# Layer-normalised cross-attention and a quantized feed-forward block with low-rank updates

A Trainium2 kernel in raw Bass, and a series of changes to it. Each change is traced through the code, then its result is given.

Sixteen batches run in four groups of four: vector and pool normalise the rows, tensor projects and attends, and scalar and vector split each operand into a high and a low float32r part for the three products in `PASSES`. Pool stores the attention result to `y_mid`; its 1792 rows are then read back as 14 tiles of 128 rows, in three chunks of four and one of two, for the feed-forward part. The feed-forward weights are dequantized from `q_int` and `w_real`, get a low-rank product added, and stay on chip from the first chunk on. Sync issues the loads, and every order between engines comes from counted semaphores such as `norm`, `y_done`, `z_lo` and `hid_hi`.

## The inputs

The reference program's inputs, by name, type and shape:

~~~text
x: float32 [16, 112, 512]
ctx_2048: float32 [16, 375, 512]
mask_BxSxS2_ff0: float32 [16, 112, 375]
L0_xattn_Wq: float32 [512, 512]
L0_xattn_bq: float32 [512]
L0_xattn_Wk: float32 [512, 512]
L0_xattn_bk: float32 [512]
L0_xattn_Wv: float32 [512, 512]
L0_xattn_bv: float32 [512]
L0_ffn_w_up_q: int32 [2048, 512]
L0_ffn_w_up_scale: float32 [2048, 8]
L0_ffn_b_up: float32 [2048]
L0_ffn_w_up_lora_a: float32 [512, 16]
L0_ffn_w_up_lora_b: float32 [16, 2048]
L0_ffn_w_down_q: int32 [512, 2048]
L0_ffn_w_down_scale: float32 [512, 32]
L0_ffn_b_down: float32 [512]
L0_ffn_w_down_lora_a: float32 [2048, 16]
L0_ffn_w_down_lora_b: float32 [16, 512]
~~~

## The kernel

This version passes the check below. Parts that the changes do not touch are left out, as marked.

~~~python
from contextlib import ExitStack
import concourse.bass as bass
from concourse import mybir
ALU = mybir.AluOpType
ACT = mybir.ActivationFunctionType
F32 = mybir.dt.float32
F32R = mybir.dt.float32r
I32 = mybir.dt.int32
P = 128
B, S, E = 16, 112, 512
CTX = 263
KEYS = S + CTX
KPAD = KEYS + 1
VROWS = 3 * P - S
H, R = 2048, 16
KT_E = E // P
GB = 4
GS = GB * S
GROUPS = B // GB
HT = H // P
CHUNK = 512
TILES = B * S // P
CT = CHUNK // P
FULL = TILES // CT
REST = TILES - FULL * CT
EPS = 1e-5
SCALE = float(E) ** -0.5
ZERO_POINT = 7.5
EARLY = 2
PASSES = ((0, 0), (0, 1), (1, 0))
def build(nc, x, mask, ctx_k, ctx_v, w_qkv, b_qk, b_v, up_q, up_s, b_up, down_q, down_s, b_down,
          lora, y_mid, y_mid_rows, out):
    with ExitStack() as ctx:
        base = nc.sbuf_base
        class Map:
            def __init__(self, at):
                self.at = at
# ... lines 38 to 91 left out
        m = Map(phase_at)
        q_int = m.sb("q_int", [P, 2, 2, E], I32)
        w_real = m.sb("w_real", [P, 2, 2, E], F32)
        up_w = [[m.sb(f"up_w{n}_{h}", [P, KT_E, P], F32R) for h in range(2)] for n in range(EARLY)]
        down_w = [[m.sb(f"down_w{n}_{h}", [P, E], F32R) for h in range(2)] for n in range(EARLY)]
        assert m.at <= rows_at
        m = Map(rows_at)
# ... lines 99 to 101 left out
        assert m.at <= rest_at - 4 * GB * E
        y_in = Map(rest_at - 4 * GB * E).sb("y_in", [P, CT, E], F32)
        m = Map(rest_at)
        hid_high.append(m.sb("hid_high1", [P, CHUNK], F32R))
        hid_low = [m.sb(f"hid_low{n}", [P, CHUNK], F32R) for n in range(2)]
        hidT = [hid_high, hid_low]
        for n in range(EARLY, HT):
            up_w.append([m.sb(f"up_w{n}_{h}", [P, KT_E, P], F32R) for h in range(2)])
            down_w.append([m.sb(f"down_w{n}_{h}", [P, E], F32R) for h in range(2)])
        assert m.at <= nc.sbuf_usable_end, m.at
        ps = ctx.enter_context(nc.psum_tensor("ps", [P, 8, 512], F32))
        QK, LN_T, V_NEW, SCORES, P_T, AV = 0, 2, 3, 4, 5, 6
        LORA_UP, LORA_DOWN, HID, ACC = 0, 1, 3, (5, 6, 7, 2)
        Z_FIRST, Z_LATER = (7, 2), (0, 1)
        def sem(name):
            return ctx.enter_context(nc.semaphore(name))
        s_x = [sem(f"s_x{n}") for n in range(GB)]
        s_xres = [sem(f"s_xres{n}") for n in range(2)]
        s_kctx = [sem(f"s_kctx{n}") for n in range(GB)]
        s_vctx = [sem(f"s_vctx{n}") for n in range(2)]
        s_mask = [sem(f"s_mask{n}") for n in range(2)]
        s_wk = [sem(f"s_wk{n}") for n in range(KT_E)]
        s_w = {n: sem(f"s_w{n}") for n in (0, 2)}
# ... lines 125 to 192 left out
        LAST = GROUPS - 1
        def groups(eng, body):
            body(0, True, False)
            with eng.Fori(1, LAST) as g:
                body(g, False, False)
            body(LAST, False, True)
        def chunks(eng, body):
            body(0, CT, CT, True)
            with eng.Fori(1, FULL - 1) as c:
                body(c, CT, CT, False)
            body(FULL - 1, CT, REST, False)
            body(FULL, REST, 0, False)
        UP_A, UP_B, DOWN_A, DOWN_B = 0, E, E + H, E + 2 * H
        @block.sync
        def _(sp):
            def load_x(b, slot):
                sp.dma_start(x_in[0:S, slot, :], x[b]).then_inc(s_x[slot], 16)
            def load_mask(b, slot):
                sp.dma_start(mask_sb[0:S, slot, 0:KEYS], mask[b]).then_inc(s_mask[slot], 16)
            def load_k(b, i):
                sp.dma_start(k_raw[:, i, :, S:KEYS], ctx_k[b]).then_inc(s_kctx[i], 16)
            def load_v(b, slot):
                sp.dma_start(v_raw[S:P, slot, 0, :], ctx_v[b, 0:P - S, :]).then_inc(s_vctx[slot], 16)
                sp.dma_start(v_raw[:, slot, 1:3, :],
                             ctx_v[b, P - S:VROWS, :].rearrange("(t p) e -> p t e", p=P)).then_inc(s_vctx[slot], 16)
            def load_res(b, slot):
                sp.dma_start(x_res[0:S, slot, :], x[b]).then_inc(s_xres[slot], 16)
            load_x(0, 0)
            for k in range(KT_E):
                cols = slice(k * E, (k + 1) * E)
                sp.dma_start(w_stage[:, 1, cols], w_qkv[1, :, cols]).then_inc(s_wk[k], 16)
                if k == 0:
                    for b in range(1, GB):
                        load_x(b, b)
            sp.dma_start(bqk_col[:], b_qk).then_inc(s_bias, 16)
            sp.dma_start(w_stage[:, 0, :], w_qkv[0]).then_inc(s_w[0], 16)
            sp.dma_start(bup_col[:], b_up).then_inc(s_bias, 16)
            sp.dma_start(bv_row[:], b_v.partition_broadcast(P)).then_inc(s_bias, 16)
            sp.dma_start(bdown_row[:], b_down.partition_broadcast(P)).then_inc(s_bias, 16)
            sp.dma_start(w_stage[:, 2, :], w_qkv[2]).then_inc(s_w[2], 16)
            load_k(0, 0)
            sp.wait_ge(lora_zero, 1)
            for quadrant in range(4):
                sp.dma_start(lora_raw[quadrant * 32:quadrant * 32 + R, :], lora).then_inc(s_lora_in, 16)
            load_mask(0, 0)
            for i in range(1, GB):
                load_k(i, i)
            for i in range(GB):
                sp.wait_ge(norm, i + 1)
                load_x(GB + i, i)
            sp.wait_ge(lora_lo, 2)
            for b in range(2):
                load_v(b, b)
            def group(g, first, last):
                for i in range(0 if first else GB):
                    if not last:
                        sp.wait_ge(norm, g * GB + i + 1)
                        load_x(g * GB + GB + i, i)
                    else:
                        if i == 0:
                            sp.wait_ge(s_ymid[0], 16 * ((CHUNK - 1) // S // 2 + 1))
                            sp.wait_ge(s_ymid[1], 16 * (((CHUNK - 1) // S + 1) // 2))
                            sp.wait_ge(norm, B)
                        load_y(i, i)
                for i in range(GB):
                    b = g * GB + i
                    if not (first and i < 2):
                        sp.wait_ge(y_done, b - 1)
                    load_res(b, i % 2)
                    if not (first and i < 2):
                        sp.wait_ge(v_lo, b - 1)
                        load_v(b, i % 2)
                    if not (last and i == GB - 1):
                        if not (first and i == 0):
                            sp.wait_ge(maxed, b)
                        load_mask(b + 1, (i + 1) % 2)
                    if not (first and i == 0) and not (last and i > 0):
                        sp.wait_ge(k_lo, b)
                        load_k(b + GB - 1, (i - 1) % GB)
                    if last and i < EARLY:
                        if i == 0:
                            sp.wait_ge(qproj, GROUPS * KT_E)
                        load_w(i)
            def load_y(t, slot):
                sp.dma_start(y_in[:, slot, :], y_mid_rows[bass.ts(t, P), :]).then_inc(s_y[slot], 16)
            def load_w(n):
                k = n % 2
                sp.dma_start(q_int[:, k, 0, :], up_q[n]).then_inc(s_q[k], 16)
                sp.dma_start(q_int[:, k, 1, :], down_q[n]).then_inc(s_q[k], 16)
                for half in range(2):
                    rows = slice(half * (P // 2), (half + 1) * (P // 2))
                    sp.dma_start(w_real[rows, k, 0, :], up_s[half, n].partition_broadcast(P // 2)).then_inc(s_q[k], 16)
                    sp.dma_start(w_real[rows, k, 1, :], down_s[half, n].partition_broadcast(P // 2)).then_inc(s_q[k], 16)
            groups(sp, group)
            def next_rows(c, following):
                for j in range(following):
                    sp.wait_ge(z_t, c * CT + j + 1)
                    load_y(c * CT + CT + j, j)
            for n in range(EARLY, HT):
                if n == 4:
                    for k in range(2):
                        sp.wait_ge(s_ymid[k], 16 * (B // 2))
                    next_rows(0, CT)
                sp.wait_ge(up_lo, n - 1)
                sp.wait_ge(down_lo, n - 1)
                load_w(n)
            def chunk(c, tiles, following, first):
                if first:
                    sp.wait_ge(lora_up_done, HT)
                    sp.wait_ge(lora_down_done, HT)
                else:
                    next_rows(c, following)
                for j in range(tiles):
                    if not first:
                        sp.wait_ge(s_out[j], 16 * c)
                    sp.dma_start(y_res[:, j, :], y_mid_rows[bass.ts(c * CT + j, P), :]).then_inc(s_res[j], 16)
# ... lines 309 to 312 left out
        def _(pool):
            pool.memset(ident[:], 0.0).then_inc(const_step, 1)
            pool.memset(minus_half[:], -0.5).then_inc(const_step, 1)
            pool.wait_ge(const_step, 2)
            pool.affine_select(out=ident[:], in_=ident[:], compare_op=ALU.not_equal, fill=1.0, base=0,
                               pattern=[[-1, P]], channel_multiplier=1).then_inc(const_ready, 1)
            pool.memset(lora_raw[:], 0.0).then_inc(lora_zero, 1)
            pool.memset(k_raw[:, :, :, KEYS:KPAD], 0.0).then_inc(pads, 1)
            pool.memset(probs[:, :, KEYS:3 * P], 0.0).then_inc(pads, 1)
            def inv_root(n, slot, rows):
                pool.wait_ge(stats, n + 1)
                pool.tensor_tensor(rstd[0:rows, slot, :], var_eps[0:rows, slot, :], minus_half[0:rows, :],
                                   ALU.pow).then_inc(root, 1)
            for b in range(GB):
                inv_root(b, b % 2, S)
            def store_mid(b, slot):
                pool.wait_ge(y_done, b + 1)
                pool.dma_start(y_mid[b], y_out[0:S, slot, :]).then_inc(s_ymid[slot], 16)
            def group(g, first, last):
                if not first:
                    store_mid(g * GB - 2, 0)
                for i in range(GB):
                    if i == 2 and not first:
                        store_mid(g * GB - 1, 1)
                    inv_root(g * GB + GB + i, i % 2, P if last else S)
                for i in range(GB - 2):
                    store_mid(g * GB + i, i % 2)
            groups(pool, group)
            store_mid(B - 2, 0)
            store_mid(B - 1, 1)
            def chunk(c, tiles, following, first):
                for j in range(following):
                    inv_root(c * CT + (B + CT + j), j % 2, P)
                for j in range(tiles):
                    pool.wait_ge(s_res[j], 16 * c + 16)
                    pool.tensor_tensor(y_res[:, j, :], y_res[:, j, :], bdown_row[:], ALU.add).then_inc(res_ready, 1)
                for j in range(tiles):
                    pool.wait_ge(out_done, c * CT + j + 1)
                    pool.dma_start(out[bass.ts(c * CT + j, P), :], y_res[:, j, :]).then_inc(s_out[j], 16)
            chunks(pool, chunk)
        @block.scalar
        def _(act):
            def w_high(which):
                act.wait_ge(s_w[which], 16)
                high = wv_split[0][:] if which == 2 else qk_split[0][:, which, :, :]
                act.activation(high.rearrange("p k f -> p (k f)"), w_stage[:, which, :],
                               ACT.Copy, scale=SCALE if which == 0 else 1.0).then_inc(w_hi, 1)
            def xt_evacuate(b, i):
                act.wait_ge(xt_t, b + 1)
                act.activation(xT_next[:, :, i * S:(i + 1) * S],
                               ps[:, LN_T, 0:KT_E * S].rearrange("p (k s) -> p k s", k=KT_E),
                               ACT.Copy).then_inc(xt_evac, 1)
            def v_high(b, half_b, slot):
# ... lines 366 to 369 left out
            def v_high_first():
                act.wait_ge(v_evac, 1)
                act.wait_ge(s_vctx[0], 32)
                act.activation(v_split[0][:], v_raw[:, 0, :, :], ACT.Copy).then_inc(v_hi, 1)
# ... lines 374 to 393 left out
            def group(g, first, last):
                for k in range(KT_E):
                    if first and k == 0:
                        act.wait_ge(xt_evac, GB)
                    elif k == 0:
                        act.wait_ge(xt_evac, g * GB + GB)
                        act.wait_ge(vproj, g * GB)
                    act.activation(xT[0][:, k, :], xT_next[:, k, :], ACT.Copy).then_inc(xt_hi, 1)
                if not first:
                    v_high(g * GB - 1, g * 2 - 1, 1)
                    p_high(g * GB - 1, False)
                for f in range(KT_E):
                    if first and f < 2:
                        w_high(2 * f)
                    elif first:
                        if f == 2:
                            act.wait_ge(s_lora_in, 64)
                            act.wait_ge(wk_lo, KT_E)
                            act.wait_ge(w_lo, 2)
                        cols = slice((f - 2) * (E + H), (f - 1) * (E + H))
                        act.activation(lora_w[:, cols], lora_raw[:, cols], ACT.Copy).then_inc(lora_hi, 1)
                    if first and f == 0:
                        act.wait_ge(s_bias, 64)
                    act.wait_ge(kproj, g * KT_E + f + 1)
                    if not first:
                        act.wait_ge(k_lo, g * GB)
                    act.activation(k_raw[:, :, f, 0:S],
                                   ps[:, QK + f % 2, 0:GS].rearrange("p (b s) -> p b s", b=GB),
                                   ACT.Identity, bias=bqk_col[:, KT_E + f:KT_E + f + 1]).then_inc(k_evac, 1)
                k_high(g, 0, first)
                if first:
                    act.wait_ge(bq_ready, 1)
                for f in range(KT_E):
                    act.wait_ge(qproj, g * KT_E + f + 1)
                    act.activation(qT[0][:, f, :], ps[:, QK + f % 2, 0:GS], ACT.Identity,
                                   bias=bq_scaled[:, f:f + 1]).then_inc(q_hi, 1)
                    if not last:
                        if f == 0:
                            act.wait_ge(xt_lo, g * KT_E + KT_E)
                        xt_evacuate(g * GB + GB + f, f)
                for i in range(GB):
                    b = g * GB + i
                    if i == 1 and first:
                        v_high_first()
                        p_high(0, True)
                    elif i > 0:
                        v_high(b - 1, g * 2 + (i - 1) // 2, (i - 1) % 2)
                        p_high(b - 1, False)
                    if i < GB - 1:
                        k_high(g, i + 1, first)
                    act.wait_ge(soft, b + 1)
                    if not (first and i < 2):
                        act.wait_ge(p_t, b - 1)
                        act.wait_ge(inv, b - 1)
                    act.activation(probs[0:S, i % 2, 0:KEYS], logits[0:S, i % 2, 0:KEYS], ACT.Exp,
                                   bias=minus_max[0:S, i % 2, :],
                                   accum_out=row_sum[0:S, i % 2, :]).then_inc(exp_done, 1)
                    if last and 1 <= i <= EARLY:
                        up_high(i - 1)
                        down_high(i - 1)
            def z_high(t, j, banks):
                act.wait_ge(z_t, t + 1)
                act.activation(zT[0][:, :, j * P:(j + 1) * P],
                               ps[:, banks[j % 2], :].rearrange("p (k s) -> p k s", k=KT_E),
                               ACT.Copy).then_inc(z_hi, 1)
            def hidden(c, n, width, first):
                act.wait_ge(up_done, c * HT + n + 1)
                if not (first and n == 0):
                    act.wait_ge(hid_lo, c * HT + n)
                act.activation(hid_raw[:, 0:width], ps[:, HID + n % 2, 0:width], ACT.Relu,
                               bias=bup_col[:, n:n + 1]).then_inc(hid_real, 1)
                if not (first and n < 2):
                    act.wait_ge(down_done, c * HT + n - 1)
                act.activation(hidT[0][n % 2][:, 0:width], ps[:, HID + n % 2, 0:width], ACT.Relu,
                               bias=bup_col[:, n:n + 1]).then_inc(hid_hi, 1)
            def up_high(n):
                act.wait_ge(up_real, n + 1)
                act.activation(up_w[n][0][:].rearrange("p k h -> p (k h)"), w_real[:, n % 2, 0, :],
                               ACT.Copy).then_inc(up_hi, 1)
            def down_high(n):
                act.wait_ge(down_real, n + 1)
                act.activation(down_w[n][0][:], w_real[:, n % 2, 1, :], ACT.Copy).then_inc(down_hi, 1)
            groups(act, group)
            for j in range(2):
                z_high(j, j, Z_FIRST)
            p_high(B - 1, False)
            for j in range(2, CT):
                z_high(j, j, Z_FIRST)
            v_high(B - 1, B // 2 - 1, 1)
            def chunk(c, tiles, following, first):
                for n in range(HT):
                    if first and n + EARLY < HT:
                        if n == 1:
                            act.wait_ge(y_done, B)
                            for k in range(2):
                                act.wait_ge(s_ymid[k], 16 * (B // 2))
                        up_high(n + EARLY)
                    hidden(c, n, tiles * P, first)
                    if first and n + EARLY < HT:
                        down_high(n + EARLY)
                for j in range(following):
                    if j == 0:
                        act.wait_ge(up_done, c * HT + HT)
                    z_high(c * CT + CT + j, j, Z_LATER)
            chunks(act, chunk)
        @block.vector
        def _(dve):
            def ln_stats(n, src, slot, rows):
                dve.bn_stats(bn_raw[0:rows, slot, :], src).then_inc(stats_step, 1)
                dve.wait_ge(stats_step, 2 * n + 1)
                dve.memset(gate[:], 0.0)
                dve.bn_aggr(mean_var[0:rows, slot, :], bn_raw[0:rows, slot, :]).then_inc(stats_step, 1)
                dve.wait_ge(stats_step, 2 * n + 2)
                dve.tensor_scalar(var_eps[0:rows, slot, :], mean_var[0:rows, slot, 1:2], EPS, None,
                                  ALU.add).then_inc(stats, 1)
            def ln_apply(n, dst, src, slot, rows):
                dve.wait_ge(root, n + 1)
                dve.tensor_scalar(dst, src, mean_var[0:rows, slot, 0:1], rstd[0:rows, slot, :],
                                  ALU.subtract, ALU.mult).then_inc(norm, 1)
            def x_stats(g, i):
                dve.wait_ge(s_x[i], g * 16 + 16)
                ln_stats(g * GB + i, x_in[0:S, i, :], i % 2, S)
            def x_apply(b, i, fresh):
                if not fresh:
                    dve.wait_ge(xt_t, b - 1)
                ln_apply(b, x_norm[0:S, i % 2, :], x_in[0:S, i, :], i % 2, S)
            def w_low(which, n):
                dve.wait_ge(w_hi, n + 1)
                hi, lo = ((wv_split[h][:] if which == 2 else qk_split[h][:, which, :, :]).rearrange("p k f -> p (k f)")
                          for h in range(2))
                hi = hi.bitcast(F32)
                dve.scalar_tensor_tensor(lo, w_stage[:, which, :], SCALE if which == 0 else 1.0, hi,
                                         ALU.mult, ALU.subtract).then_inc(w_lo, 1)
            for b in range(0, GB, 2):
                x_stats(0, b)
# ... lines 529 to 535 left out
            def v_evacuate(b, slot, fresh):
                dve.wait_ge(vproj, b + 1)
                if not fresh:
                    dve.wait_ge(v_lo, b - 1)
                dve.tensor_tensor(v_raw[0:S, slot, 0, :], ps[0:S, V_NEW, :], bv_row[0:S, :],
                                  ALU.add).then_inc(v_evac, 1)
            def v_low(b, slot):
                dve.wait_ge(v_hi, b + 1)
# ... lines 544 to 550 left out
            def k_low(b, i):
                dve.wait_ge(k_hi, b + 1)
                dve.tensor_tensor(kT[1][:], k_raw[:, i, :, :], kT[0][:].bitcast(F32),
                                  ALU.subtract).then_inc(k_lo, 1)
            def softmax_shift(b, half_b, slot, fresh):
# ... lines 556 to 564 left out
                dve.tensor_scalar(minus_max[0:S, slot, :], row_max[0:S, slot, :], -1.0, None,
                                  ALU.mult).then_inc(soft, 1)
            def attended(b, half_b, slot, fresh):
                dve.wait_ge(exp_done, b + 1)
                dve.reciprocal(inv_sum[0:S, slot, :], row_sum[0:S, slot, :]).then_inc(inv, 1)
                dve.wait_ge(inv, b + 1)
                dve.wait_ge(av_done, b + 1)
                dve.wait_ge(s_xres[slot], half_b * 16 + 16)
                if not fresh:
                    dve.wait_ge(s_ymid[slot], half_b * 16)
                dve.scalar_tensor_tensor(y_out[0:S, slot, :], ps[0:S, AV, :], inv_sum[0:S, slot, :],
                                         x_res[0:S, slot, :], ALU.mult, ALU.add).then_inc(y_done, 1)
            def lora_low(half):
                dve.wait_ge(lora_hi, half + 1)
                a, b, na, nb = ((UP_A, UP_B, E, H), (DOWN_A, DOWN_B, H, E))[half]
                for at, rows, n in ((a, slice(64, 128), na), (b, slice(32, 64), nb), (b, slice(96, 128), nb)):
                    part = lora_w[rows, at:at + n]
                    low = dve.tensor_tensor(part, lora_raw[rows, at:at + n], part.bitcast(F32), ALU.subtract)
                low.then_inc(lora_lo, 1)
            def rows_stats(g, i, last):
                if last:
                    y_stats(i, 16, i % 2, i)
                else:
                    x_stats(g + 1, i)
            def rows_apply(g, i, last):
                if last:
                    y_apply(i, i % 2, i)
                else:
                    x_apply(g * GB + GB + i, i, False)
            def group(g, first, last):
                for k in range(KT_E):
                    dve.wait_ge(xt_hi, g * KT_E + k + 1)
                    dve.tensor_tensor(xT[1][:, k, :], xT_next[:, k, :], xT[0][:, k, :].bitcast(F32),
                                      ALU.subtract).then_inc(xt_lo, 1)
                if first:
                    w_low(0, 0)
                    w_low(2, 1)
                    dve.wait_ge(s_bias, 64)
                    dve.tensor_scalar(bq_scaled[:], bqk_col[:, 0:KT_E], SCALE, None, ALU.mult).then_inc(bq_ready, 1)
                else:
                    attended(g * GB - 2, g * 2 - 1, 0, False)
                    v_low(g * GB - 1, 1)
                    p_low(g * GB - 1)
                rows_stats(g, 0, last)
                rows_stats(g, 1, last)
                rows_apply(g, 0, last)
                rows_apply(g, 1, last)
                if first:
                    lora_low(0)
                else:
                    attended(g * GB - 1, g * 2 - 1, 1, False)
                k_low(g * GB, 0)
                rows_stats(g, 2, last)
                rows_stats(g, 3, last)
                for f in range(KT_E):
                    dve.wait_ge(q_hi, g * KT_E + f + 1)
                    dve.scalar_tensor_tensor(qT[1][:, f, :], ps[:, QK + f % 2, 0:GS], bq_scaled[:, f:f + 1],
                                             qT[0][:, f, :].bitcast(F32), ALU.add, ALU.subtract).then_inc(q_lo, 1)
                    if f < 2:
                        rows_apply(g, 2 + f, last)
                if first:
                    lora_low(1)
                for i in range(GB):
                    b = g * GB + i
                    if i > 0:
                        v_low(b - 1, (i - 1) % 2)
                        p_low(b - 1)
                    softmax_shift(b, g * 2 + i // 2, i % 2, first and i < 2)
                    if i < GB - 1:
                        k_low(b + 1, i + 1)
                    v_evacuate(b, i % 2, first and i < 2)
                    if 0 < i < GB - 1:
                        attended(b - 1, g * 2, i - 1, first)
                    if last and 1 <= i <= EARLY:
                        prepare(i - 1)
            def y_stats(t, c16, slot, j):
                dve.wait_ge(s_y[j], c16)
                ln_stats(t + B, y_in[:, j, :], slot, P)
            def y_apply(t, slot, j):
                ln_apply(t + B, y_in[:, j, :], y_in[:, j, :], slot, P)
            def z_low(t, j, banks):
                dve.wait_ge(z_hi, t + 1)
                dve.tensor_tensor(zT[1][:, :, j * P:(j + 1) * P],
                                  ps[:, banks[j % 2], :].rearrange("p (k s) -> p k s", k=KT_E),
                                  zT[0][:, :, j * P:(j + 1) * P].bitcast(F32), ALU.subtract).then_inc(z_lo, 1)
            def prepare(n):
                k = n % 2
                dve.wait_ge(s_q[k], 96 * (n // 2) + 96)
                for part, bank, step, real, product in ((0, LORA_UP, up_step, up_real, lora_up_done),
                                                        (1, LORA_DOWN, down_step, down_real, lora_down_done)):
                    w = w_real[:, k, part, :]
                    dve.scalar_tensor_tensor(w, q_int[:, k, part, :], -ZERO_POINT, w,
                                             ALU.add, ALU.mult).then_inc(step, 1)
                    dve.wait_ge(step, n + 1)
                    dve.wait_ge(product, n + 1)
                    dve.tensor_tensor(w, ps[:, bank, :], w, ALU.add).then_inc(real, 1)
                dve.wait_ge(up_hi, n + 1)
                dve.tensor_tensor(up_w[n][1][:].rearrange("p k h -> p (k h)"), w_real[:, k, 0, :],
                                  up_w[n][0][:].rearrange("p k h -> p (k h)").bitcast(F32),
                                  ALU.subtract).then_inc(up_lo, 1)
                dve.wait_ge(down_hi, n + 1)
                dve.tensor_tensor(down_w[n][1][:], w_real[:, k, 1, :], down_w[n][0][:].bitcast(F32),
                                  ALU.subtract).then_inc(down_lo, 1)
            groups(dve, group)
            for j in range(2):
                z_low(j, j, Z_FIRST)
            attended(B - 2, B // 2 - 1, 0, False)
            p_low(B - 1)
            for j in range(2, CT):
                z_low(j, j, Z_FIRST)
            v_low(B - 1, 1)
            def chunk(c, tiles, following, first):
                for n in range(HT):
                    if first and n + EARLY < HT:
                        prepare(n + EARLY)
                    if first and n == 0:
                        attended(B - 1, B // 2 - 1, 1, False)
                    if n % 2 == 0 and n >= HT // 2 and (n - HT // 2) // 2 < following:
                        j = (n - HT // 2) // 2
                        y_stats(c * CT + (CT + j), 16 * c + 32, j % 2, j)
                    dve.wait_ge(hid_hi, c * HT + n + 1)
                    if not (first and n < 2):
                        dve.wait_ge(down_done, c * HT + n - 1)
                    dve.tensor_tensor(hidT[1][n % 2][:, 0:tiles * P], hid_raw[:, 0:tiles * P],
                                      hidT[0][n % 2][:, 0:tiles * P].bitcast(F32), ALU.subtract).then_inc(hid_lo, 1)
                    if n % 2 == 0 and n >= HT // 2 and (n - HT // 2) // 2 < following:
                        j = (n - HT // 2) // 2
                        y_apply(c * CT + (CT + j), j % 2, j)
                for j in range(following):
                    z_low(c * CT + (CT + j), j, Z_LATER)
                for j in range(tiles):
                    dve.wait_ge(down_done, c * HT + HT)
                    dve.wait_ge(res_ready, c * CT + j + 1)
                    dve.tensor_tensor(y_res[:, j, :], ps[:, ACC[j], :], y_res[:, j, :], ALU.add).then_inc(out_done, 1)
            chunks(dve, chunk)
        @block.tensor
        def _(pe):
# ... lines 702 to 709 left out
            def x_transpose(b, slot, fresh):
                pe.wait_ge(norm, b + 1)
                if not fresh:
                    pe.wait_ge(xt_evac, b)
                for k in range(KT_E):
                    last = pe.transpose(ps[:, LN_T, k * S:(k + 1) * S], x_norm[0:S, slot, k * P:(k + 1) * P],
                                        ident[0:S, 0:S])
                last.then_inc(xt_t, 1)
            def p_transpose(b, slot, fresh):
# ... lines 719 to 726 left out
                last.then_inc(p_t, 1)
            def attend(b, fresh):
                pe.wait_ge(p_lo, b + 1)
                pe.wait_ge(v_lo, b + 1)
                if not fresh:
                    pe.wait_ge(y_done, b)
                product(ps[0:S, AV, :], lambda h, t: pT[h][:, t, :], lambda h, t: v_split[h][:, t, :], 3, av_done)
            pe.wait_ge(const_ready, 1)
            for b in range(GB):
                x_transpose(b, b % 2, b == 0)
            def group(g, first, last):
                for which, done in ((1, kproj), (0, qproj)):
                    if first and which == 0:
                        pe.wait_ge(w_lo, 1)
                    for f in range(KT_E):
                        if which == 1 and f < 2 and not first:
                            pe.wait_ge(q_lo, g * KT_E - 1 + f)
                        elif which == 1 and f >= 2:
                            pe.wait_ge(k_evac, g * KT_E + f - 1)
                        elif which == 0 and f < 2:
                            pe.wait_ge(k_evac, g * KT_E + f + 3)
                        elif which == 0:
                            pe.wait_ge(q_lo, g * KT_E + f - 1)
                        for k in range(KT_E):
                            if which == 1 and f == 0:
                                pe.wait_ge(xt_lo, g * KT_E + k + 1)
                                if first:
                                    pe.wait_ge(wk_lo, k + 1)
                            for a, b in PASSES:
                                mm = pe.matmul(ps[:, QK + f % 2, 0:GS],
                                               qk_split[a][:, which, k, f * P:(f + 1) * P], xT[b][:, k, :],
                                               start=(k == 0 and (a, b) == PASSES[0]),
                                               stop=(k == KT_E - 1 and (a, b) == PASSES[-1]))
                        mm.then_inc(done, 1)
                        if which == 0 and not last:
                            x_transpose(g * GB + GB + f, f % 2, False)
                    if which == 1 and not first:
                        attend(g * GB - 1, False)
                for i in range(GB):
                    b = g * GB + i
                    pe.wait_ge(k_lo, b + 1)
                    pe.wait_ge(q_lo, g * KT_E + KT_E)
                    if not (first and i == 0):
                        pe.wait_ge(maxed, b)
                    product(ps[0:S, SCORES, 0:KPAD], lambda h, k: qT[h][:, k, i * S:(i + 1) * S],
                            lambda h, k: kT[h][:, k, :], KT_E, scored)
                    if first and i == 0:
                        pe.wait_ge(w_lo, 2)
                    else:
                        pe.wait_ge(v_evac, b)
                    product(ps[0:S, V_NEW, :], lambda h, k: xT[h][:, k, i * S:(i + 1) * S],
                            lambda h, k: wv_split[h][:, k, :], KT_E, vproj)
                    if last and i == GB - 1:
                        for j in range(2):
                            z_transpose(j, j, True, Z_FIRST)
                    if i > 0:
                        attend(b - 1, first and i == 1)
                    p_transpose(b, i % 2, first and i == 0)
                    if last and 1 <= i <= EARLY:
                        lora_products(i - 1)
            def z_transpose(t, j, fresh, banks):
                pe.wait_ge(norm, t + B + 1)
                if not fresh:
                    pe.wait_ge(z_lo, t - 1)
                for k in range(KT_E):
                    last = pe.transpose(ps[:, banks[j % 2], k * P:(k + 1) * P], y_in[:, j, k * P:(k + 1) * P], ident[:])
                last.then_inc(z_t, 1)
            def lora_products(n):
                pe.wait_ge(q_lo, GROUPS * KT_E)
                if n > 0:
                    pe.wait_ge(up_real, n)
                for k in range(KT_E):
                    last = pe.matmul(ps[:, LORA_UP, k * P:(k + 1) * P], lora_w[:, UP_A + k * P:UP_A + (k + 1) * P],
                                     lora_w[:, UP_B + n * P:UP_B + (n + 1) * P], start=True, stop=True)
                last.then_inc(lora_up_done, 1)
                if n > 0:
                    pe.wait_ge(down_real, n)
                pe.matmul(ps[:, LORA_DOWN, :], lora_w[:, DOWN_A + n * P:DOWN_A + (n + 1) * P],
                          lora_w[:, DOWN_B:DOWN_B + E], start=True, stop=True).then_inc(lora_down_done, 1)
            def up(c, n, width, first):
                if first:
                    pe.wait_ge(up_lo, n + 1)
                if not (first and n < 2):
                    pe.wait_ge(hid_hi, c * HT + n - 1)
                product(ps[:, HID + n % 2, 0:width], lambda h, k: up_w[n][h][:, k, :],
                        lambda h, k: zT[h][:, k, 0:width], KT_E, up_done)
            def down(c, n, tiles, first):
                if first:
                    pe.wait_ge(down_lo, n + 1)
                pe.wait_ge(hid_lo, c * HT + n + 1)
                for j in range(tiles):
                    if n == 0 and not first:
                        pe.wait_ge(out_done, (c - 1) * CT + j + 1)
                    for a, b in PASSES:
                        mm = pe.matmul(ps[:, ACC[j], :], hidT[a][n % 2][:, j * P:(j + 1) * P], down_w[n][b][:],
                                       start=(n == 0 and (a, b) == PASSES[0]),
                                       stop=(n == HT - 1 and (a, b) == PASSES[-1]))
                mm.then_inc(down_done, 1)
            groups(pe, group)
            for j in range(2, CT):
                z_transpose(j, j, False, Z_FIRST)
            def chunk(c, tiles, following, first):
                for n in range(HT):
                    if first and n + EARLY < HT:
                        lora_products(n + EARLY)
                    if n == 0:
                        pe.wait_ge(z_lo, c * CT + tiles)
                    if first and n == 0:
                        pe.wait_ge(v_evac, B)
                    if first and n == 1:
                        pe.wait_ge(maxed, B)
                    up(c, n, tiles * P, first)
                    if first and n == 0:
                        attend(B - 1, False)
                    if first and n == 1:
                        pe.wait_ge(y_done, B)
                    if n > 0:
                        down(c, n - 1, tiles, first)
                if first:
                    pe.wait_ge(up_real, HT)
                    pe.wait_ge(down_real, HT)
                for j in range(min(2, following)):
                    z_transpose(c * CT + (CT + j), j, False, Z_LATER)
                down(c, HT - 1, tiles, first)
                for j in range(2, following):
                    z_transpose(c * CT + (CT + j), j, False, Z_LATER)
            chunks(pe, chunk)
def kernel(x, ctx_2048, mask_BxSxS2_ff0, L0_xattn_Wq, L0_xattn_bq, L0_xattn_Wk, L0_xattn_bk, L0_xattn_Wv,
           L0_xattn_bv, L0_ffn_w_up_q, L0_ffn_w_up_scale, L0_ffn_b_up, L0_ffn_w_up_lora_a, L0_ffn_w_up_lora_b,
           L0_ffn_w_down_q, L0_ffn_w_down_scale, L0_ffn_b_down, L0_ffn_w_down_lora_a, L0_ffn_w_down_lora_b):
    import concourse.bacc as bacc
    import numpy as np
    from concourse.bass_utils import run_bass_kernel_spmd
    x, ctx, mask = (np.asarray(a) for a in (x, ctx_2048, mask_BxSxS2_ff0))
    tail = ctx[:, :CTX]
    mask = np.concatenate([mask[:, :, CTX:], mask[:, :, :CTX]], axis=2)
    ctx_k = tail.reshape(B, CTX, KT_E, P).transpose(0, 3, 2, 1)
    ctx_v = np.zeros((B, VROWS, E), ctx.dtype)
    ctx_v[:, :CTX] = tail
    w_qkv = np.stack([np.asarray(w).reshape(E, KT_E, P).transpose(2, 1, 0).reshape(P, KT_E * E)
                      for w in (L0_xattn_Wq, L0_xattn_Wk, L0_xattn_Wv)])
    b_qk = np.concatenate([np.asarray(b).reshape(KT_E, P).T for b in (L0_xattn_bq, L0_xattn_bk)], axis=1)
    per = P // 64
    up_q = np.asarray(L0_ffn_w_up_q).reshape(HT, P, KT_E, P).transpose(0, 3, 2, 1).reshape(HT, P, E)
    up_s = np.asarray(L0_ffn_w_up_scale).reshape(HT, P, KT_E, per).transpose(3, 0, 2, 1).reshape(per, HT, E)
    down_q = np.asarray(L0_ffn_w_down_q).reshape(E, HT, P).transpose(1, 2, 0)
    down_s = np.asarray(L0_ffn_w_down_scale).reshape(E, HT, per).transpose(2, 1, 0)
    lora = np.concatenate([np.asarray(L0_ffn_w_up_lora_a).T, np.asarray(L0_ffn_w_up_lora_b),
                           np.asarray(L0_ffn_w_down_lora_a).T, np.asarray(L0_ffn_w_down_lora_b)], axis=1)
    arrays = {
        "x": x, "mask": mask, "ctx_k": ctx_k, "ctx_v": ctx_v, "w_qkv": w_qkv, "b_qk": b_qk,
        "b_v": np.asarray(L0_xattn_bv), "up_q": up_q, "up_s": up_s,
        "b_up": np.asarray(L0_ffn_b_up).reshape(HT, P).T, "down_q": down_q, "down_s": down_s,
        "b_down": np.asarray(L0_ffn_b_down), "lora": lora,
    }
    arrays = {f"in_{name}": np.ascontiguousarray(a) for name, a in arrays.items()}
    nc = bacc.Bacc("TRN2", target_bir_lowering=False, num_devices=1)
    args = {name[3:]: nc.dram_tensor(name, a.shape, mybir.dt.from_np(a.dtype), kind="ExternalInput").ap()
            for name, a in arrays.items()}
    y_mid = nc.dram_tensor("y_mid", (B, S, E), F32, kind="Internal").ap()
    out = nc.dram_tensor("out_0", (B * S, E), F32, kind="ExternalOutput").ap()
    build(nc, y_mid=y_mid, y_mid_rows=y_mid.rearrange("b s e -> (b s) e"), out=out, **args)
    result = run_bass_kernel_spmd(nc, [arrays], core_ids=[0])
    return result.results[0]["out_0"].reshape(B, S, E)
~~~

## The check

Each version is built for the chip and then run in the instruction-level simulator with its race detector on. The run must end, and the outputs must be finite and agree with the reference within bounds. A version can fail by a data race (a PSUM bank conflict among them), a semaphore race, a deadlock, NaN or inf, wrong values, a read of memory that it has not written, or a refusal by the build. The simulator fills memory that was never written with NaN and refuses most reads of bytes that still belong to an earlier tile.

## Change 1, to the kernel above

~~~diff
--- before.py
+++ after.py
@@ -237,14 +237,11 @@
             load_mask(0, 0)
             for i in range(1, GB):
                 load_k(i, i)
-            for i in range(GB):
-                sp.wait_ge(norm, i + 1)
-                load_x(GB + i, i)
             sp.wait_ge(lora_lo, 2)
             for b in range(2):
                 load_v(b, b)
             def group(g, first, last):
-                for i in range(0 if first else GB):
+                for i in range(GB):
                     if not last:
                         sp.wait_ge(norm, g * GB + i + 1)
                         load_x(g * GB + GB + i, i)
~~~

The change deletes the sync preamble's loop that reloads `x_in` for the second group, and lets the first `group` call issue those loads instead, after `wait_ge(lora_lo, 2)` and the first two `load_v` calls. Two things are to be checked: whether `lora_lo` can reach 2 without any `load_x` queued behind that wait, and whether each moved `load_x` overwrites its `x_in` slot only after `ln_apply` has read it.

`lora_low(0)` and `lora_low(1)` add one each to `lora_lo`, so a count of 2 needs both. In vector's first `group`, `lora_low(0)` stands after `rows_stats(g, 0, last)`, which calls `x_stats(1, 0)` and there waits for `s_x[0]` to reach `g * 16 + 16`, which is 32. Sync's preamble adds 16 through `load_x(0, 0)`. The next 16 come from `load_x(4, 0)`, which the diff puts into `group`, behind `sp.wait_ge(lora_lo, 2)`.

Sync therefore waits for two vector calls, and vector waits at 16 of 32 for a load that sync has not issued. Pool's `inv_root(4, 0, S)` needs `stats` 5 and tensor's `x_transpose(4, 0, False)` needs `norm` 5; both lie behind the same vector wait, so neither breaks the circle.

The guard of the moved loads is intact: with `g` = 0, `sp.wait_ge(norm, g * GB + i + 1)` asks for `i + 1`, and `norm` is raised by the `ln_apply` that reads `x_in[0:S, i, :]`. That order is safe but is never reached, and the kernel deadlocks.

Verdict: it deadlocks.

Result: the version deadlocked.

~~~text
DeadlockException: Deadlock detected!
simulate(): machine quiescent with 24 timeline(s) still parked — deadlock:
  core 0 I-1635: parked on SemWait { wait: SyncWait { sync_type: semaphore, id: 100, ant_name: Some("s_x0"), wait_mode: sem_ge_imm, wait_value: Some(32), wait_reg: None }, receive_overhead_ns: 7 }
  core 0 I-1637: parked on DeviceAcquire { device: Engine { engine: DVE, component: WAIT_STAGE }, role: OTHER, parts: DeviceParts { mask: 65535, mode: 0 } }
  core 0 I-1638: parked on DeviceAcquire { device: Engine { engine: DVE, component: WAIT_STAGE }, role: OTHER, parts: DeviceParts { mask: 65535, mode: 0 } }
  core 0 I-1640: parked on DeviceAcquire { device: Engine { engine: DVE, component: WAIT_STAGE }, role: OTHER, parts: DeviceParts { mask: 65535, mode: 0 } }
[cut]
~~~

## Change 2, to the kernel above

~~~diff
--- before.py
+++ after.py
@@ -653,11 +653,11 @@
                 for part, bank, step, real, product in ((0, LORA_UP, up_step, up_real, lora_up_done),
                                                         (1, LORA_DOWN, down_step, down_real, lora_down_done)):
                     w = w_real[:, k, part, :]
-                    dve.scalar_tensor_tensor(w, q_int[:, k, part, :], -ZERO_POINT, w,
-                                             ALU.add, ALU.mult).then_inc(step, 1)
                     dve.wait_ge(step, n + 1)
                     dve.wait_ge(product, n + 1)
                     dve.tensor_tensor(w, ps[:, bank, :], w, ALU.add).then_inc(real, 1)
+            def weights_low(n):
+                k = n % 2
                 dve.wait_ge(up_hi, n + 1)
                 dve.tensor_tensor(up_w[n][1][:].rearrange("p k h -> p (k h)"), w_real[:, k, 0, :],
                                   up_w[n][0][:].rearrange("p k h -> p (k h)").bitcast(F32),
~~~

The change takes the `scalar_tensor_tensor` that combines `q_int` with `w_real` out of `prepare`, and puts the subtractions that form the low weight parts under a new function, `weights_low`. Two things are to be checked: whether `up_step` and `down_step` still reach `n + 1` for the waits in `prepare`, and whether `up_lo` and `down_lo` still reach the counts that sync and tensor wait for.

In the kernel each `prepare(n)` runs `scalar_tensor_tensor` twice, and its `.then_inc(step, 1)` adds one to `up_step` and one to `down_step`. The diff deletes that instruction and keeps `dve.wait_ge(step, n + 1)`. The first call is `prepare(0)`, in the last group at `i` = 1. `load_w(0)` is six transfers, so `s_q[0]` reaches 96, and vector goes on to wait for `up_step` 1 with the count at 0.

Vector stops there just after the `attended` of batch 12, with `y_done` at 13 and `p_low(13)` still ahead. Scalar's `up_high(0)` waits for `up_real` 1, tensor's `attend(13, False)` for `p_lo` 14, sync's `load_res` of batch 15 and pool's store of batch 13 for `y_done` 14. All four need vector instructions behind its wait, so nothing moves.

`weights_low` holds the increments of `up_lo` and `down_lo`, and the diff adds no call to it. Sync's `sp.wait_ge(up_lo, n - 1)` and tensor's `pe.wait_ge(up_lo, n + 1)` would starve too. This second fault stands after each engine's `groups`, so the `up_step` wait is met first.

Verdict: it deadlocks.

Result: the version deadlocked.

~~~text
DeadlockException: Deadlock detected!
simulate(): machine quiescent with 7 timeline(s) still parked — deadlock:
  The program has branches, so an instruction said to be still to come may never run.
  Core 0: DVE is stuck at I-2098 (EventSemaphore, just before kernel.py:658): up_step (Sem184) is 0 and must be >= 1. Nothing found on this core adds to it.
  Core 0: PE is stuck at I-3520 (EventSemaphore, just before kernel.py:707): p_lo (Sem181) is 13 and must be >= 14. DVE I-2106 (TensorTensor, kernel.py:548) would add 1, but comes 5 instructions after I-2098, where DVE is stuck; 2 more instructions would add to it.
[cut]
~~~

## Change 3, to the kernel above

~~~diff
--- before.py
+++ after.py
@@ -112,7 +112,7 @@
         ps = ctx.enter_context(nc.psum_tensor("ps", [P, 8, 512], F32))
         QK, LN_T, V_NEW, SCORES, P_T, AV = 0, 2, 3, 4, 5, 6
         LORA_UP, LORA_DOWN, HID, ACC = 0, 1, 3, (5, 6, 7, 2)
-        Z_FIRST, Z_LATER = (7, 2), (0, 1)
+        Z_FIRST, Z_LATER = (7, 2, 7, 2), (0, 1, HID, 1)
         def sem(name):
             return ctx.enter_context(nc.semaphore(name))
         s_x = [sem(f"s_x{n}") for n in range(GB)]
@@ -289,7 +289,7 @@
                     sp.wait_ge(z_t, c * CT + j + 1)
                     load_y(c * CT + CT + j, j)
             for n in range(EARLY, HT):
-                if n == 4:
+                if n == 6:
                     for k in range(2):
                         sp.wait_ge(s_ymid[k], 16 * (B // 2))
                     next_rows(0, CT)
@@ -332,9 +332,9 @@
                 if not first:
                     store_mid(g * GB - 2, 0)
                 for i in range(GB):
-                    if i == 2 and not first:
-                        store_mid(g * GB - 1, 1)
                     inv_root(g * GB + GB + i, i % 2, P if last else S)
+                if not first:
+                    store_mid(g * GB - 1, 1)
                 for i in range(GB - 2):
                     store_mid(g * GB + i, i % 2)
             groups(pool, group)
~~~

The change lengthens `Z_FIRST` and `Z_LATER` to four entries, moves sync's `next_rows(0, CT)` from `n == 4` to `n == 6`, and puts pool's `store_mid(g * GB - 1, 1)` after all four `inv_root` calls. Two things are to be checked: whether all four `inv_root` calls can complete before that store is issued, and whether sync reaches `n == 6` without needing the rows `next_rows` loads.

`inv_root(n, ...)` waits for `stats` `n + 1`, and vector's four `rows_stats` calls stand ahead of its `for i in range(GB)` loop. Between the second and third stands `attended(g * GB - 1, g * 2 - 1, 1, False)`, which needs `16 * (2g - 1)` on `s_ymid[1]`. The odd batches up to `4g - 3` supply that, and pool stored them in earlier groups. The moved store, batch `4g - 1`, is first needed at `i` = 2, where `attended` asks for `32g` before rewriting slot 1 of `y_out`. All four roots come earlier, so they complete without it.

At `n` = 6 sync has issued `load_w(2)` to `load_w(5)`, and `n` = 5 asked for 4 on `up_lo` and `down_lo`: weights 0 to 3, ready by vector's chunk step 1. The rows are first awaited by `y_stats(4, 32, 0, 0)` at step 8. `next_rows` follows 128 on each `s_ymid`, due after step 0's `attended`, and needs `z_t` 4, from transposes ahead of tensor's chunks. `load_w(6)` is needed from step 4 only. The longer tuples are still indexed `banks[j % 2]`.

Verdict: it passes the check.

Result: the version passed the check.

## Change 4, on top of change 3

~~~diff
--- before.py
+++ after.py
@@ -454,7 +454,7 @@
             def z_high(t, j, banks):
                 act.wait_ge(z_t, t + 1)
                 act.activation(zT[0][:, :, j * P:(j + 1) * P],
-                               ps[:, banks[j % 2], :].rearrange("p (k s) -> p k s", k=KT_E),
+                               ps[:, banks[j], :].rearrange("p (k s) -> p k s", k=KT_E),
                                ACT.Copy).then_inc(z_hi, 1)
             def hidden(c, n, width, first):
                 act.wait_ge(up_done, c * HT + n + 1)
@@ -611,8 +611,6 @@
                 rows_apply(g, 1, last)
                 if first:
                     lora_low(0)
-                else:
-                    attended(g * GB - 1, g * 2 - 1, 1, False)
                 k_low(g * GB, 0)
                 rows_stats(g, 2, last)
                 rows_stats(g, 3, last)
@@ -624,6 +622,8 @@
                         rows_apply(g, 2 + f, last)
                 if first:
                     lora_low(1)
+                else:
+                    attended(g * GB - 1, g * 2 - 1, 1, False)
                 for i in range(GB):
                     b = g * GB + i
                     if i > 0:
@@ -635,8 +635,10 @@
                     v_evacuate(b, i % 2, first and i < 2)
                     if 0 < i < GB - 1:
                         attended(b - 1, g * 2, i - 1, first)
+                    if last and i > 1:
+                        weights_low(i - 2)
                     if last and 1 <= i <= EARLY:
-                        prepare(i - 1)
+                        real_weights(i - 1)
             def y_stats(t, c16, slot, j):
                 dve.wait_ge(s_y[j], c16)
                 ln_stats(t + B, y_in[:, j, :], slot, P)
@@ -645,19 +647,23 @@
             def z_low(t, j, banks):
                 dve.wait_ge(z_hi, t + 1)
                 dve.tensor_tensor(zT[1][:, :, j * P:(j + 1) * P],
-                                  ps[:, banks[j % 2], :].rearrange("p (k s) -> p k s", k=KT_E),
+                                  ps[:, banks[j], :].rearrange("p (k s) -> p k s", k=KT_E),
                                   zT[0][:, :, j * P:(j + 1) * P].bitcast(F32), ALU.subtract).then_inc(z_lo, 1)
-            def prepare(n):
+            def real_weights(n):
                 k = n % 2
                 dve.wait_ge(s_q[k], 96 * (n // 2) + 96)
+                for part, step in ((0, up_step), (1, down_step)):
+                    w = w_real[:, k, part, :]
+                    dve.scalar_tensor_tensor(w, q_int[:, k, part, :], -ZERO_POINT, w,
+                                             ALU.add, ALU.mult).then_inc(step, 1)
                 for part, bank, step, real, product in ((0, LORA_UP, up_step, up_real, lora_up_done),
                                                         (1, LORA_DOWN, down_step, down_real, lora_down_done)):
                     w = w_real[:, k, part, :]
-                    dve.scalar_tensor_tensor(w, q_int[:, k, part, :], -ZERO_POINT, w,
-                                             ALU.add, ALU.mult).then_inc(step, 1)
                     dve.wait_ge(step, n + 1)
                     dve.wait_ge(product, n + 1)
                     dve.tensor_tensor(w, ps[:, bank, :], w, ALU.add).then_inc(real, 1)
+            def weights_low(n):
+                k = n % 2
                 dve.wait_ge(up_hi, n + 1)
                 dve.tensor_tensor(up_w[n][1][:].rearrange("p k h -> p (k h)"), w_real[:, k, 0, :],
                                   up_w[n][0][:].rearrange("p k h -> p (k h)").bitcast(F32),
@@ -676,7 +682,8 @@
             def chunk(c, tiles, following, first):
                 for n in range(HT):
                     if first and n + EARLY < HT:
-                        prepare(n + EARLY)
+                        real_weights(n + EARLY)
+                        weights_low(n + EARLY)
                     if first and n == 0:
                         attended(B - 1, B // 2 - 1, 1, False)
                     if n % 2 == 0 and n >= HT // 2 and (n - HT // 2) // 2 < following:
@@ -760,8 +767,8 @@
                         mm.then_inc(done, 1)
                         if which == 0 and not last:
                             x_transpose(g * GB + GB + f, f % 2, False)
-                    if which == 1 and not first:
-                        attend(g * GB - 1, False)
+                if not first:
+                    attend(g * GB - 1, False)
                 for i in range(GB):
                     b = g * GB + i
                     pe.wait_ge(k_lo, b + 1)
@@ -789,7 +796,7 @@
                 if not fresh:
                     pe.wait_ge(z_lo, t - 1)
                 for k in range(KT_E):
-                    last = pe.transpose(ps[:, banks[j % 2], k * P:(k + 1) * P], y_in[:, j, k * P:(k + 1) * P], ident[:])
+                    last = pe.transpose(ps[:, banks[j], k * P:(k + 1) * P], y_in[:, j, k * P:(k + 1) * P], ident[:])
                 last.then_inc(z_t, 1)
             def lora_products(n):
                 pe.wait_ge(q_lo, GROUPS * KT_E)
@@ -835,21 +842,25 @@
                         pe.wait_ge(v_evac, B)
                     if first and n == 1:
                         pe.wait_ge(maxed, B)
+                    if n == HT - 1:
+                        if first:
+                            pe.wait_ge(up_real, HT)
+                            pe.wait_ge(down_real, HT)
+                        for j in range(min(2, following)):
+                            z_transpose(c * CT + (CT + j), j, False, Z_LATER)
                     up(c, n, tiles * P, first)
+                    if n == HT - 1 and following > 2:
+                        pe.wait_ge(hid_hi, c * HT + HT - 1)
+                        z_transpose(c * CT + (CT + 2), 2, True, Z_LATER)
                     if first and n == 0:
                         attend(B - 1, False)
                     if first and n == 1:
                         pe.wait_ge(y_done, B)
                     if n > 0:
                         down(c, n - 1, tiles, first)
-                if first:
-                    pe.wait_ge(up_real, HT)
-                    pe.wait_ge(down_real, HT)
-                for j in range(min(2, following)):
-                    z_transpose(c * CT + (CT + j), j, False, Z_LATER)
+                if following > 3:
+                    z_transpose(c * CT + (CT + 3), 3, False, Z_LATER)
                 down(c, HT - 1, tiles, first)
-                for j in range(2, following):
-                    z_transpose(c * CT + (CT + j), j, False, Z_LATER)
             chunks(pe, chunk)
 def kernel(x, ctx_2048, mask_BxSxS2_ff0, L0_xattn_Wq, L0_xattn_bq, L0_xattn_Wk, L0_xattn_bk, L0_xattn_Wv,
            L0_xattn_bv, L0_ffn_w_up_q, L0_ffn_w_up_scale, L0_ffn_b_up, L0_ffn_w_up_lora_a, L0_ffn_w_up_lora_b,
~~~

The change indexes the z banks by `j`, moves later z transposes around the last `up`, delays each later group's first `attend` and second `attended`, and splits `prepare` into `real_weights` and `weights_low`. Two things are to be checked: whether bank `HID` is free of `hidden`'s reads when the third later `z_transpose` writes it, and whether everything ahead of the delayed `attended` can proceed without its `y_done`.

`hidden` reads bank `HID + n % 2` twice, and the second read raises `hid_hi`. Bank `HID` was last filled for `n` = 14; `up` for 15 writes bank 4. The third transpose follows `pe.wait_ge(hid_hi, c * HT + HT - 1)`, 15 increments into the chunk. ScalarE's queue is strict FIFO by the Trainium skill's page "PSUM — Partial Sum Buffer", so step 14 has been read. The next `up` into that bank follows `pe.wait_ge(z_lo, c * CT + tiles)`, after `z_low` has read it.

The delayed `attended` raises `y_done` to `4g`. Ahead of it stand `k_low`, the last two `rows_stats` and the `q_lo` loop with two `rows_apply`. Sync issues the four row loads before its loop, where `y_done` `4g` is asked at `i` = 1. Pool runs four `inv_root` before `store_mid(g * GB - 1, 1)`, as in the version it starts from. Tensor finishes both projections, served by that `q_lo` loop, then `attend(g * GB - 1, False)`, which asks only `4g - 1`; `attend` of batch `4g` comes later. Nothing ahead needs the delayed increment. Of the moved transposes, the first two take `norm` from vector's steps 8 and 10, and the fourth waits for `z_lo` of tile `4c + 5`, the earlier user of bank 1. Each `weights_low` follows its `real_weights`.

Verdict: it passes the check.

Result: the version passed the check.

## Change 5, on top of change 4

~~~diff
--- before.py
+++ after.py
@@ -842,25 +842,21 @@
                         pe.wait_ge(v_evac, B)
                     if first and n == 1:
                         pe.wait_ge(maxed, B)
-                    if n == HT - 1:
-                        if first:
-                            pe.wait_ge(up_real, HT)
-                            pe.wait_ge(down_real, HT)
-                        for j in range(min(2, following)):
-                            z_transpose(c * CT + (CT + j), j, False, Z_LATER)
                     up(c, n, tiles * P, first)
-                    if n == HT - 1 and following > 2:
-                        pe.wait_ge(hid_hi, c * HT + HT - 1)
-                        z_transpose(c * CT + (CT + 2), 2, True, Z_LATER)
                     if first and n == 0:
                         attend(B - 1, False)
                     if first and n == 1:
                         pe.wait_ge(y_done, B)
                     if n > 0:
                         down(c, n - 1, tiles, first)
-                if following > 3:
-                    z_transpose(c * CT + (CT + 3), 3, False, Z_LATER)
+                if first:
+                    pe.wait_ge(up_real, HT)
+                    pe.wait_ge(down_real, HT)
+                for j in range(min(2, following)):
+                    z_transpose(c * CT + (CT + j), j, False, Z_LATER)
                 down(c, HT - 1, tiles, first)
+                for j in range(2, following):
+                    z_transpose(c * CT + (CT + j), j, False, Z_LATER)
             chunks(pe, chunk)
 def kernel(x, ctx_2048, mask_BxSxS2_ff0, L0_xattn_Wq, L0_xattn_bq, L0_xattn_Wk, L0_xattn_bk, L0_xattn_Wv,
            L0_xattn_bv, L0_ffn_w_up_q, L0_ffn_w_up_scale, L0_ffn_b_up, L0_ffn_w_up_lora_a, L0_ffn_w_up_lora_b,
~~~

The change moves the later z transposes out of tensor's `n` loop, two before the final `down` and the rest after it, all with `fresh` False, and drops the `hid_hi` wait before the third. Two things are to be checked: whether the third transpose writes bank `HID` only after `hidden` has read it for `HT - 2`, and whether the fourth writes bank 1 only after `z_low` has read the second.

Third transpose: `j` = 2 takes `Z_LATER[2]`, bank `HID`, whose last matmul output was for `n` = 14. It now follows `down(c, HT - 1, tiles, first)`, whose matmuls follow `pe.wait_ge(hid_lo, c * HT + n + 1)`, or `16c + 16`. Vector raises `hid_lo` for step 15 only after `hid_hi` is `16c + 16`, and that count comes after both reads by `hidden` for step 14. Matmuls start in program order by the Trainium skill's page "TensorE: Matmul & The Clock Gate", so the transpose stays behind that wait. Before the next chunk's `up` refills the bank, tensor waits for `z_lo` of all its tiles.

Fourth transpose: with `t` = `4c + 7`, `pe.wait_ge(z_lo, t - 1)` asks for `4c + 6`, which counts tiles 0 to `4c + 5`. Tile `4c + 5` is `j` = 1, the earlier user of bank 1, and its `z_low` follows its `z_high`.

Neither transpose's `z_lo` wait can stick. The first two transposes precede the final `down`, so scalar's `z_high`, which needs `up_done` `16c + 16`, and vector's `z_low` for them need nothing from that `down`.

Verdict: it passes the check.

Result: the version passed the check.
